# A change to a kernel

A Trainium2 kernel in raw Bass. Each change is traced through the code before it is run; then its result is given, and at the end why.

## The inputs

From the reference program:

~~~python
kernel_name = 'mk_adj_ffn_d1_adj_r2_26b363'
_drawn_inputs = setup_inputs
def setup_inputs(seed: int=0):
    np.random.seed(seed)
    _w = jnp.asarray
    def _rec_inputs():
        import jax
        import jax.numpy as jnp
        _gk = jax.random.key(seed)
        x = -0.0005207 + 1.001 * jax.random.normal(jax.random.fold_in(_gk, 1), (32, 256, 256), jnp.float32)
        _a = jax.random.bernoulli(jax.random.fold_in(_gk, 2), 0.015625, (32, 256, 256))
        adj = _a.astype(jnp.int32)
        return (x, adj)
    x, adj = _rec_inputs()
    def _L0_gnn_setup():
        import jax, jax.numpy as jnp
        import numpy as np
        NEG_INF = -1e+30
        NEG_SLOPE = 0.2
        key = jax.random.key(seed)
        k1, k2, k3, k4, k5 = jax.random.split(key, 5)
        B, N, D, H = (2, 1024, 256, 8)
        k = D // H
        return {'x': jax.random.normal(k1, (B, N, D), dtype=jnp.float32), 'A': jax.random.randint(k2, (B, N, N), 0, 2, dtype=jnp.int32), 'W_proj': jax.random.normal(k3, (D, D), dtype=jnp.float32) * (1.0 / np.sqrt(D)), 'W_att': jax.random.normal(k4, (H, 2 * k), dtype=jnp.float32) * (1.0 / np.sqrt(2 * k)), 'b_att': jax.random.normal(k5, (H,), dtype=jnp.float32) * 0.01}
    _L0_gnn_all = _L0_gnn_setup()
    _L0_gnn_in = {k: v for k, v in _L0_gnn_all.items() if k in ('W_proj', 'W_att', 'b_att')}
    del _L0_gnn_all
    def _L0_ffn_setup():
        import jax, jax.numpy as jnp
        import numpy as np
        B, C, IN_LEN, OUT_LEN, E, TOP_K, N_I = (1, 4096, 256, 256, 8, 2, 16)
        key = jax.random.key(seed)
        ks = jax.random.split(key, 8)
        w = lambda k, shape, sc=0.02: jax.random.normal(k, shape, dtype=jnp.float32) * sc
        return {'x': jax.random.normal(ks[0], (B, C, IN_LEN), dtype=jnp.float32), 'Ins_tk': jax.random.normal(ks[1], (B, N_I, OUT_LEN), dtype=jnp.float32), 'gate_w': w(ks[2], (IN_LEN, E)), 'expert_w': w(ks[3], (E, IN_LEN, OUT_LEN)), 'expert_b': jnp.zeros((E, OUT_LEN), dtype=jnp.float32), 'gamma_w': w(ks[4], (E, OUT_LEN)), 'beta_w': w(ks[5], (E, OUT_LEN, OUT_LEN)), 'rmod_w': w(ks[6], (OUT_LEN, E))}
    _L0_ffn_all = _L0_ffn_setup()
    _L0_ffn_in = {k: v for k, v in _L0_ffn_all.items() if k in ('Ins_tk', 'gate_w', 'expert_w', 'expert_b', 'gamma_w', 'beta_w', 'rmod_w')}
    del _L0_ffn_all
    return {'x': x, 'adj': adj, 'L0_gnn_W_proj': _L0_gnn_in['W_proj'], 'L0_gnn_W_att': _L0_gnn_in['W_att'], 'L0_gnn_b_att': _L0_gnn_in['b_att'], 'L0_ffn_Ins_tk': _L0_ffn_in['Ins_tk'], 'L0_ffn_gate_w': _L0_ffn_in['gate_w'], 'L0_ffn_expert_w': _L0_ffn_in['expert_w'], 'L0_ffn_expert_b': _L0_ffn_in['expert_b'], 'L0_ffn_gamma_w': _L0_ffn_in['gamma_w'], 'L0_ffn_beta_w': _L0_ffn_in['beta_w'], 'L0_ffn_rmod_w': _L0_ffn_in['rmod_w']}
def setup_inputs(seed=0):
    import zlib
    import numpy as np
    out = dict(_drawn_inputs(seed))
    spreads = {'L0_ffn_expert_b': (0.0, 0.8)}
    factors = {'L0_gnn_b_att': 22.269,
     'L0_ffn_Ins_tk': 2.781,
     'L0_ffn_gate_w': 3.451,
     'L0_ffn_expert_w': 8.0,
     'L0_ffn_gamma_w': 8.0,
     'L0_ffn_beta_w': 2.882,
     'L0_ffn_rmod_w': 6.505}
    for name, (base, spread) in spreads.items():
        noise = np.random.default_rng([zlib.crc32(name.encode()), seed]).standard_normal(out[name].shape)
        drawn = base * np.exp(spread * noise) if base else spread * noise
        out[name] = jnp.asarray(drawn.astype(out[name].dtype))
    for name, factor in factors.items():
        out[name] = (out[name] * factor).astype(out[name].dtype)
    return out
~~~

## The kernel

This version passes the check below. Parts that the changes do not touch are left out, as marked.

~~~python
from contextlib import ExitStack
import concourse.bass as bass
from concourse import mybir
F32 = mybir.dt.float32
F32R = mybir.dt.float32r
BF16 = mybir.dt.bfloat16
I32 = mybir.dt.int32
ALU = mybir.AluOpType
ACT = mybir.ActivationFunctionType
AX = mybir.AxisListType
P = 128
EPS = 1e-5
SLOPE = 0.2
MASKED = -1e30
SENTINEL = -3e38
BOUND = 30.0
AR = 2
RING = 8
PARTS = 3
LAG = 5
def program(nc, x, adj, W_proj, W_att, b_att, ins_tk, gate_w, expert_w, expert_b, gamma_t, beta_w, rmod_w, out):
    G, N, D = x.shape
    H, two_k = W_att.shape
    KH = two_k // 2
    E = gate_w.shape[1]
    NI = ins_tk.shape[1]
    T = N // P
    K = D // P
    HA = 2 * H
    X1 = KH + 1
    assert T == 2 and K == 2 and H * KH == D and D == N and E == 8 and G % 2 == 0
    row_dram = nc.dram_tensor("row_dram", [2, H * N], F32, kind="Internal").ap()
    with ExitStack() as ctx:
        def sb(name, shape, dt=F32):
            return ctx.enter_context(nc.sbuf_tensor(name, shape, dt))
        def bank(name, n=1):
            return ctx.enter_context(nc.psum_tensor(name, [P, 512] if n == 1 else [P, n, 512], F32))
        def sem(name):
            return ctx.enter_context(nc.semaphore(name))
        x_all = sb("x_all", [P, G, T, D])
        abc = x_all[:, RING:2 * RING].rearrange("p (b g) t d -> p b (g t d)", b=2)
        beta_sb = x_all[:, RING:2 * RING].rearrange("p (k g) t d -> p k (g t) d", k=K)
        ybuf = x_all[:, 2 * RING:2 * RING + 6]
        adj_ring = sb("adj_ring", [P, AR, T, N], I32)
        ident = sb("ident", [P, P])
        ident16 = sb("ident16", [P, P], BF16)
# ... lines 47 to 52 left out
        batt = sb("batt", [P, H])
# ... lines 54 to 58 left out
        Q = big[:, :, :, :].rearrange("p k e d -> p (k e d)").bitcast(BF16).rearrange("p (b u h i) -> p b u h i", b=2, u=T, h=H)
# ... lines 60 to 81 left out
        V = Vr[0:E, :]
# ... lines 83 to 95 left out
        fTh = sb("fTh", [P, 2, K, T, P], F32R)
        fTl = sb("fTl", [P, 2, K, T, P], F32R)
        xh1 = sb("xh1", [P, 2, T, H, X1])
        ab = sb("ab", [P, T, HA])
        asrc2 = sb("asrc2", [P, 2, T, H])
        negb = sb("negb", [P, 2, T, H])
        beta2 = sb("beta2", [P, T, H, 2])
        rho = sb("rho", [P, 2, T, H])
        mb = sb("mb", [P, T, T, P], BF16)
        mtn = sb("mtn", [P, 2, T, N], BF16)
        mt = sb("mt", [P, 2, T, N], BF16)
        arow = sb("arow", [H, N])
        xe = sb("xe", [P, T, H, 2, X1])
        xp = sb("xp", [P, 2, T, PARTS, H * 2 * X1], BF16)
# ... lines 110 to 145 left out
        yfold = sb("yfold", [P, 2, T, D])
        bT, bX, bS = bank("bT"), bank("bX"), bank("bS")
        bR = bank("bR", 2)
# ... lines 149 to 151 left out
        names = """id_zero id_one eye16 consts w_in att_in small_in exp_in beta_in watt_prod watt_sum wp_hi wp_lo
            insm_mm insm_sb mod_mm mod_sb diag gate_hi gate_lo exp_scaled exp_hi exp_lo bet_mm v_raw v_hi v_lo v_sel v_sb
            wsq_d wsq_mm bnd_max bnd_ok flag_d x_in adj_in"""
        fast_names = """a_stats a_mv a_var a_rstd a_xn a_xT a_hi a_lo a_xp a_ev a_src a_neg a_beta a_mb a_mT a_mneg a_rT a_row
            row_out abc_in b_q b_mt b_rho b_xe b_p0 b_r b_p1 b_p2 b_S b_Sb
            r_mm r_t0 r_n r_e r_ds r_rd r_o r_z r_x1
            c_stats c_mv c_var c_rstd c_xn c_xT c_hi c_lo c_lT c_lTs c_lb c_lg c_m8 c_vals c_lgm c_rep c_sel c_ex c_sum
            c_rec c_es c_cmb c_ch c_cl c_c3 c_cT c_cTs
# ... lines 160 to 165 left out
        s.update(zip(slow_names.split(), (s[n] for n in fast_names.split())))
        assert len(slow_names.split()) <= len(fast_names.split())
        def held(eng, name, value, const=("id_one", 2)):
            if isinstance(value, int):
                eng.wait_ge(s[name], value)
            else:
                register = eng.to_reg(value)
                eng.wait_ge(s[const[0]], const[1])
                eng.wait_ge(s[name], register)
        def fast_path(eng):
            eng.wait_ge(s["flag_d"], 1)
            return eng.value_load(flag[0:1, 0:1], min_val=0, max_val=1)
        def iterations(eng, body, end=G):
            def graphs(it):
                return [it - i if 0 <= it - i < G else None for i in range(LAG + 1)]
            for it in range(LAG + 1):
                body(it % 2, *graphs(it))
            with eng.Fori(LAG + 1, end, 2) as it:
                body(0, *(it - i for i in range(LAG + 1)))
                body(1, *(it + 1 - i for i in range(LAG + 1)))
            for it in range(end, G + LAG):
                body(it % 2, *graphs(it))
# ... lines 188 to 209 left out
            def body(par, a, b, r, c, d, f):
                if a is not None and not (isinstance(a, int) and a + 1 == G):
                    sp.wait_ge(s["x_in"], (a + 1) * 16)
                    load_x(a + 1, (a + 1) % RING)
                    sp.wait_ge(s["adj_in"], (a + 1) * 16)
                    if not isinstance(a, int) or a >= 1:
                        sp.wait_ge(s["a_mb"], a)
                    load_adj(a + 1, 1 - par)
                if a is not None:
                    sp.wait_ge(s["a_row"], a + 1)
                    if isinstance(a, int) and a == 0:
                        sp.wait_ge(s["bet_mm"], 1)
                    sp.dma_start(row_dram[par].rearrange("(h i) -> h i", h=H), arow[:, :]).then_inc(s["row_out"], 16)
                    sp.wait_ge(s["row_out"], (a + 1) * 16)
                    sp.dma_start(abc[:, par], row_dram[par].partition_broadcast(P)).then_inc(s["abc_in"], 16)
                if f is not None:
                    sp.wait_ge(s["f_fin"], f + 1)
                    sp.dma_start(out[f].rearrange("(p t) d -> p t d", t=T), acc2[:, 1 - par]).then_inc(s["f_out"], 16)
# ... lines 228 to 247 left out
        def _(pool):
# ... lines 249 to 269 left out
            def rsqrt(pre, g, m, v, o):
                held(pool, pre + "_mv", (g + 1) * T)
                pool.tensor_scalar(v[:, :], m[:, :, 1], EPS, 1.0, ALU.add, ALU.mult).then_inc(s[pre + "_var"], 1)
                pool.wait_ge(s[pre + "_var"], g + 1)
                pool.tensor_tensor(o[:, :], v[:, :], mhalf[:, :], ALU.pow).then_inc(s[pre + "_rstd"], 1)
            def fold(t, g, q, n):
                y = ybuf[:, 3 * t:3 * t + 3]
                if n == 0:
                    pool.wait_ge(s["d_act"], g * 6 + (3 if t == 0 else 5))
                    pool.tensor_tensor(y[:, 0], y[:, 0], y[:, 1], ALU.add).then_inc(s["d_pool"], 1)
                if n == 1:
                    pool.wait_ge(s["d_act"], g * 6 + (4 if t == 0 else 6))
                    pool.wait_ge(s["d_pool"], g * 6 + 3 * t + 1)
                    pool.tensor_tensor(y[:, 0], y[:, 0], y[:, 2], ALU.add).then_inc(s["d_pool"], 1)
                    pool.wait_ge(s["d_pool"], g * 6 + 3 * t + 2)
                    pool.tensor_tensor(yfold[:, q, t, :], y[:, 0, 0, :], y[:, 0, 1, :], ALU.add).then_inc(s["d_pool"], 1)
            def body(par, a, b, r, c, d, f):
                other = 1 - par
                xe_t = xe[:, :, :, :, :].rearrange("p t h c k -> p t (h c k)")
# ... lines 289 to 295 left out
                def quotient(t):
                    pool.wait_ge(s["r_rd"], r * T + t + 1)
                    pool.tensor_tensor(oo[:, t, :].rearrange("p (h k) -> p h k", h=H), nn[:, t, :, 0:KH],
                                       rden[:, t, :].unsqueeze(2).broadcast_to([P, H, KH]), ALU.mult).then_inc(s["r_o"], 1)
# ... lines 300 to 303 left out
                if b is not None:
                    weighed()
                if f is not None:
                    fold(1, f, other, 1)
                if r is not None:
                    quotient(0)
                if b is not None:
                    pool.wait_ge(s["b_p0"], b + 1)
                    pool.tensor_tensor(xe_t, xe_t, xp[:, other, :, 0, :], ALU.subtract).then_inc(s["b_r"], 1)
                if d is not None:
                    fold(0, d, par, 0)
                if b is not None:
                    pool.wait_ge(s["b_p1"], b + 1)
                    pool.tensor_tensor(xp[:, other, :, 2, :], xe_t, xp[:, other, :, 1, :], ALU.subtract).then_inc(s["b_p2"], 1)
                if r is not None:
                    quotient(1)
                if d is not None:
                    fold(0, d, par, 1)
                    fold(1, d, par, 0)
            with pool.If(fast_path(pool) == 1):
                iterations(pool, body)
            with pool.Else():
# ... lines 326 to 340 left out
        def _(act):
            act.preload_act_table(ACT.Exp)
            def body(par, a, b, r, c, d, f):
                other = 1 - par
                def scaled(k, y):
                    if d is None:
                        return
                    q, t = (k - 1) // T, (k - 1) % T
                    act.wait_ge(s["d_mm"], d * 9 + k + 1)
                    act.wait_ge(s["c_cmb"], d + 1)
                    if not (isinstance(d, int) and d == 0):
                        act.wait_ge(s["d_pool"], (d - 1) * 6 + 3 * (t + 1))
                    for i in range(2):
                        ins = act.activation(ybuf[:, y, i, :], bE[k % 3][:, i * D:(i + 1) * D], ACT.Copy,
                                             scale=cmb2[:, par, t, 2 * q + i:2 * q + i + 1])
                    ins.then_inc(s["d_act"], 1)
                def evacuate(t):
                    act.wait_ge(s["a_xp"], a * T + t + 1)
                    act.activation(xh1[:, par, t, :, 0:KH], bX[:, 0:D].rearrange("p (h k) -> p h k", h=H), ACT.Copy)
                    act.activation(ab[:, t, :], bX[:, D:D + HA], ACT.Copy).then_inc(s["a_ev"], 1)
                def part(i, ready):
                    act.wait_ge(s[ready], b + 1)
                    act.activation(xp[:, other, :, i, :], xe[:, :, :, :, :].rearrange("p t h c k -> p t (h c k)"),
                                   ACT.Copy).then_inc(s[f"b_p{i}"], 1)
                scaled(1, 0)
                if b is not None:
                    if not (isinstance(b, int) and b < 2):
                        act.wait_ge(s["r_t0"], (b - 1) * T)
                    act.wait_ge(s["a_neg"], b + 1)
                    act.activation(rho[:, other].rearrange("p t h -> p (t h)"), asrc2[:, other].rearrange("p t h -> p (t h)"),
                                   ACT.Exp, scale=1.0 - SLOPE).then_inc(s["b_rho"], 1)
                if a is not None:
                    act.wait_ge(s["a_xT"], a + 1)
                    act.activation(xTh[:, :, :, :].rearrange("p k t n -> p (k t n)"), bT[:, :], ACT.Copy).then_inc(s["a_hi"], 1)
                if b is not None:
                    part(0, "b_xe")
                scaled(2, 3)
                if a is not None:
                    evacuate(0)
                if c is not None:
                    act.wait_ge(s["c_xT"], c + 1)
                    act.activation(fTh[:, other].rearrange("p k t n -> p (k t n)"), bT[:, :], ACT.Copy).then_inc(s["c_hi"], 1)
                if a is not None:
                    act.wait_ge(s["a_mT"], a + 1)
                    act.activation(mtn[:, par].rearrange("p u i -> p (u i)"), bS[:, 0:N].bitcast(BF16), ACT.Copy,
                                   scale=-1.0).then_inc(s["a_mneg"], 1)
                scaled(3, 1)
                if a is not None:
                    evacuate(1)
                if b is not None:
                    part(1, "b_r")
                if c is not None:
                    act.wait_ge(s["c_lT"], c + 1)
                    act.activation(lgT[:, :], bS[0:E, 0:N], ACT.Copy).then_inc(s["c_lTs"], 1)
                if a is not None:
                    act.wait_ge(s["a_ev"], (a + 1) * T)
                    act.activation(beta2[:, :, :, 0], ab[:, :, H:HA], ACT.Exp)
                    act.activation(beta2[:, :, :, 1], ab[:, :, H:HA], ACT.Exp, scale=SLOPE).then_inc(s["a_beta"], 1)
                    act.wait_ge(s["a_rT"], a + 1)
                    if not (isinstance(a, int) and a == 0):
                        act.wait_ge(s["row_out"], a * 16)
                    act.activation(arow[:, :], bS[0:H, 0:N], ACT.Copy).then_inc(s["a_row"], 1)
                if b is not None:
                    act.wait_ge(s["b_S"], b + 1)
                    act.activation(sbc[:, other, :], bX[:, 0:D], ACT.Copy).then_inc(s["b_Sb"], 1)
                scaled(5, 2)
                if c is not None:
                    act.wait_ge(s["c_lgm"], c + 1)
                    act.activation(ex[:, :, :].rearrange("p t e -> p (t e)"), lgm[:, :, :].rearrange("p t e -> p (t e)"),
                                   ACT.Exp).then_inc(s["c_ex"], 1)
                scaled(6, 4)
                if c is not None:
                    act.wait_ge(s["c_cT"], c + 1)
                    act.activation(cT3[:, other].rearrange("e t n -> e (t n)"), bS[0:3 * E, 0:N], ACT.Copy).then_inc(s["c_cTs"], 1)
                scaled(8, 5)
            with act.If(fast_path(act) == 1):
                iterations(act, body)
            with act.Else():
# ... lines 419 to 438 left out
        def _(dve):
# ... lines 440 to 489 left out
            def v_rows():
# ... lines 491 to 498 left out
                dve.wait_ge(s["v_sel"], 1)
                dve.scalar_tensor_tensor(V3[:, :], Vh[:, :].bitcast(F32), rowsel[:, 0:1], Vl[:, :], ALU.mult, ALU.add).then_inc(s["v_sb"], 1)
            def body(par, a, b, r, c, d, f):
                other = 1 - par
                def targets(h):
                    if b is None:
                        return
                    if h == 0:
                        dve.wait_ge(s["abc_in"], (b + 1) * 16)
                        dve.wait_ge(s["a_mneg"], b + 1)
                    for u in range(T):
                        dve.scalar_tensor_tensor(Q[:, other, u, h, :], abc[:, other, h * N:(h + 1) * N],
                                                 negb[:, other, u, h:h + 1], mtn[:, other, u, :], ALU.is_gt, ALU.mult).then_inc(s["b_q"], 1)
                def experts(k, last):
                    if d is None:
                        return
                    q, t = (k - 1) // T, (k - 1) % T
                    dve.wait_ge(s["d_mm"], d * 9 + k + 1)
                    dve.wait_ge(s["d_dve"], d * 3 + 1)
                    dve.scalar_tensor_tensor(acc2[:, par, t, :], bE[k % 3][:, 0:D], cmb2[:, par, t, 2 * q:2 * q + 1],
                                             acc2[:, par, t, :], ALU.mult, ALU.add).then_inc(s["d_link"], 1)
                    dve.wait_ge(s["d_link"], d * 2 + last)
                    dve.scalar_tensor_tensor(acc2[:, par, t, :], bE[k % 3][:, D:2 * D], cmb2[:, par, t, 2 * q + 1:2 * q + 2],
                                             acc2[:, par, t, :], ALU.mult, ALU.add).then_inc(s["d_dve"], 1)
                def row_sums(t):
                    if r is None:
                        return
                    i = r * T + t + 1
                    sums = bR[:, :, 0:H // 2 * 2 * X1].rearrange("p f (h c) -> p f h c", c=2 * X1)
                    halves = nt[:, t].rearrange("p (f h) k -> p f h k", f=2)
                    dve.wait_ge(s["r_mm"], i)
                    dve.wait_ge(s["b_rho"], r + 1)
                    dve.tensor_tensor(halves, sums[:, :, :, 0:X1],
                                      rho[:, par, t, :].rearrange("p (f h) -> p f h", f=2).unsqueeze(3).broadcast_to([P, 2, H // 2, X1]),
                                      ALU.mult).then_inc(s["r_t0"], 1)
                    dve.wait_ge(s["r_t0"], i)
                    dve.tensor_tensor(nn[:, t].rearrange("p (f h) k -> p f h k", f=2), sums[:, :, :, X1:2 * X1], halves,
                                      ALU.subtract).then_inc(s["r_n"], 1)
                def row_weights(t):
                    if r is None:
                        return
                    i = r * T + t + 1
                    dve.wait_ge(s["r_n"], i)
                    dve.tensor_scalar(emp[:, t, :], nn[:, t, 0, KH:X1], 0.0, None, ALU.is_equal).then_inc(s["r_e"], 1)
                    dve.wait_ge(s["r_e"], i)
                    dve.tensor_scalar(dsum[:, t, :], nn[:, t, :, KH], emp[:, t, :], None, ALU.add).then_inc(s["r_ds"], 1)
                    dve.wait_ge(s["r_ds"], i)
                    dve.reciprocal(rden[:, t, :], dsum[:, t, :]).then_inc(s["r_rd"], 1)
                def row_out(t):
                    if r is None:
                        return
                    i = r * T + t + 1
                    dve.wait_ge(s["r_o"], i)
                    dve.wait_ge(s["b_Sb"], r + 1)
                    dve.scalar_tensor_tensor(oo[:, t, :], sbc[:, par, :], emp[:, t, :], oo[:, t, :], ALU.mult, ALU.add).then_inc(s["r_z"], 1)
                    dve.wait_ge(s["r_z"], i)
                    dve.scalar_tensor_tensor(x_all[:, r % RING, t, :], oo[:, t, :], 0.0, x_all[:, r % RING, t, :], ALU.max,
                                             ALU.add).then_inc(s["r_x1"], 1)
                def statistics(g, ready, rows, st, m, pre):
                    held(dve, ready, rows)
                    for t in range(T):
                        dve.bn_stats(st[:, t, :], x_all[:, g % RING, t, :]).then_inc(s[pre + "_stats"], 1)
                    held(dve, pre + "_stats", (g + 1) * T)
                    for t in range(T):
                        dve.bn_aggr(m[:, t, :], st[:, t, :]).then_inc(s[pre + "_mv"], 1)
                def normalise(g, to, m, rs, pre):
                    dve.wait_ge(s[pre + "_rstd"], g + 1)
                    for t in range(T):
                        dve.tensor_scalar(to[:, t, :], x_all[:, g % RING, t, :], m[:, t, 0:1], rs[:, t:t + 1], ALU.subtract,
                                          ALU.mult).then_inc(s[pre + "_xn"], 1)
                def lower(g, hi, lo, pre):
                    dve.wait_ge(s[pre + "_hi"], g + 1)
                    dve.tensor_tensor(lo.rearrange("p k t n -> p (k t n)"), bT[:, :],
                                      hi.rearrange("p k t n -> p (k t n)").bitcast(F32), ALU.subtract).then_inc(s[pre + "_lo"], 1)
                def neighbour_mask():
                    dve.wait_ge(s["adj_in"], (a + 1) * 16)
                    for t in range(T):
                        ins = dve.tensor_scalar(mb[:, t], adj_ring[:, par, t, :].rearrange("p (q u) -> p u q", u=T), 0, None, ALU.is_gt)
                    ins.then_inc(s["a_mb"], 1)
                def source_terms():
                    dve.wait_ge(s["a_ev"], (a + 1) * T)
                    dve.tensor_tensor(asrc2[:, par], ab[:, :, 0:H], batt[:, :].unsqueeze(1).broadcast_to([P, T, H]),
                                      ALU.add).then_inc(s["a_src"], 1)
                    dve.tensor_scalar(negb[:, par], ab[:, :, H:HA], -1.0, None, ALU.mult).then_inc(s["a_neg"], 1)
                def base():
                    dve.wait_ge(s["d_mm"], d * 9 + 1)
                    if not (isinstance(d, int) and d <= 1):
                        dve.wait_ge(s["f_out"], (d - 1) * 16)
                    dve.tensor_tensor(acc2[:, par], bE[0][:, :].rearrange("p (t d) -> p t d", t=T), x_all[:, d % RING],
                                      ALU.add).then_inc(s["d_dve"], 1)
# ... lines 589 to 622 left out
                    statistics(c, "r_x1", (c + 1) * T, stats2, mv2, "c")
                if b is not None:
                    dve.wait_ge(s["a_mneg"], b + 1)
                    dve.tensor_scalar(mt[:, other], mtn[:, other], -1.0, None, ALU.mult).then_inc(s["b_mt"], 1)
                if a is not None:
                    normalise(a, xn, mv, rstd, "a")
                if c is not None:
                    normalise(c, xf, mv2, rstd2, "c")
                if a is not None:
                    neighbour_mask()
                targets(0)
                if d is not None:
                    base()
                if a is not None:
                    lower(a, xTh[:, :, :, :], xTl[:, :, :, :], "a")
                row_sums(0)
                row_weights(0)
                targets(1)
                if c is not None:
                    lower(c, fTh[:, other], fTl[:, other], "c")
                row_out(0)
                targets(2)
                if a is not None:
                    source_terms()
                if f is not None:
                    dve.wait_ge(s["d_pool"], (f + 1) * 6)
                    dve.wait_ge(s["d_dve"], (f + 1) * 3)
                    dve.tensor_tensor(acc2[:, other], acc2[:, other], yfold[:, other], ALU.add).then_inc(s["f_fin"], 1)
                targets(3)
                targets(4)
                experts(4, 1)
                row_sums(1)
                row_weights(1)
                targets(5)
                if c is not None:
                    best_two()
                targets(6)
                if c is not None:
                    combine()
                row_out(1)
                experts(7, 2)
                targets(7)
                if isinstance(a, int) and a == 0:
                    expert_parts()
                    v_rows()
# ... lines 668 to 775 left out
        def _(pe):
# ... lines 777 to 807 left out
            def body(par, a, b, r, c, d, f):
# ... lines 809 to 814 left out
                def chunk(k):
                    if d is None:
                        return
                    freed = {0: ("d_act", 5, 1), 1: ("d_dve", 3, 1), 2: ("d_act", 6, 1), 3: ("d_dve", 1, 0),
                             4: ("d_act", 1, 0), 5: ("d_act", 2, 0), 6: ("d_act", 3, 0), 7: ("d_dve", 2, 0), 8: ("d_act", 4, 0)}
                    name, count, back = freed[k]
                    if not (back and isinstance(d, int) and d == 0):
                        pe.wait_ge(s[name], (d - back) * (3 if name == "d_dve" else 6) + count)
                    if k == 0:
                        if isinstance(d, int) and d == 0:
                            pe.wait_ge(s["v_sb"], 1)
# ... lines 826 to 837 left out
                def neighbours(t, half):
                    if r is None:
                        return
                    if t == 0 and half == 0:
                        pe.wait_ge(s["b_q"], (r + 1) * T * H)
                        pe.wait_ge(s["b_p2"], r + 1)
                    if half == 0 and not (isinstance(r, int) and r * T + t == 0):
                        pe.wait_ge(s["r_n"], r * T + t)
# ... lines 846 to 851 left out
                                          start=at + u + i == 0, stop=False, skip_group_check=True)
                    for u in range(T):
                        for i in range(PARTS):
                            mm = pe.matmul(bR[:, half, 0:H * X1].rearrange("p (h c) -> p h c", c=2 * X1)[:, :, X1:2 * X1],
                                           mt[:, par, u, t * P:(t + 1) * P],
                                           xp[:, par, u, i, half * H * X1:(half + 1) * H * X1].rearrange("p (h c) -> p h c", c=2 * X1)[:, :, X1:2 * X1],
                                           start=False, stop=u == T - 1 and i == PARTS - 1, skip_group_check=True)
                    if half == 1:
                        mm.then_inc(s["r_mm"], 1)
# ... lines 861 to 868 left out
                    mm.then_inc(s[done], 1)
                def mask_turned():
                    pe.wait_ge(s["a_mb"], a + 1)
                    if c is not None and not (isinstance(c, int) and c == 0):
                        pe.wait_ge(s["c_cTs"], c)
                    elif not (isinstance(a, int) and a == 0):
                        pe.wait_ge(s["a_row"], a)
                    for u in range(T):
                        for t in range(T):
                            mm = pe.transpose(bS[:, 0:N].bitcast(BF16)[:, (u * T + t) * P:(u * T + t + 1) * P], mb[:, t, u, :], ident16[:, :])
                    mm.then_inc(s["a_mT"], 1)
                def logits():
                    if a is not None:
                        pe.wait_ge(s["a_mneg"], a + 1)
                    else:
                        pe.wait_ge(s["c_cTs"], c)
                    if isinstance(c, int) and c == 0:
                        pe.wait_ge(s["gate_lo"], 1)
                    pe.wait_ge(s["c_lo"], c + 1)
# ... lines 888 to 890 left out
                def source_rows():
                    pe.wait_ge(s["a_src"], a + 1)
                    if c is not None:
                        held(pe, "c_lTs", c + 1)
                    else:
                        held(pe, "a_mneg", a + 1)
                    for t in range(T):
                        mm = pe.transpose(bS[0:H, t * P:(t + 1) * P], asrc2[:, par, t, :], ident[:, :])
                    mm.then_inc(s["a_rT"], 1)
                def node_mean():
                    if a is not None:
# ... lines 902 to 915 left out
                if a is not None:
                    pe.wait_ge(s["a_lo"], a + 1)
                    if not (isinstance(a, int) and a <= 1):
                        pe.wait_ge(s["b_Sb"], a - 1)
                    projection(0)
                if c is not None:
                    turn(bT, c, xf, "c_xn", "c_xT")
                if a is not None:
                    mask_turned()
                chunk(3)
                if a is not None:
                    pe.wait_ge(s["a_ev"], a * T + 1)
                    projection(1)
                if c is not None:
# ... lines 930 to 932 left out
                    source_rows()
                chunk(4)
                neighbours(1, 1)
                if c is not None:
                    if a is not None:
                        held(pe, "a_row", a + 1)
                    held(pe, "c_lTs", c + 1)
                    for t in range(T):
                        mm = pe.transpose(bS[:, t * E:(t + 1) * E], lgT[:, t * P:(t + 1) * P], ident[0:E, 0:E])
# ... lines 942 to 1021 left out
_INS = ["x", "adj", "L0_gnn_W_proj", "L0_gnn_W_att", "L0_gnn_b_att", "L0_ffn_Ins_tk", "L0_ffn_gate_w",
        "L0_ffn_expert_w", "L0_ffn_expert_b", "L0_ffn_gamma_w", "L0_ffn_beta_w", "L0_ffn_rmod_w"]
def kernel(**inputs):
# ... lines 1025 to 1029 left out
    for name in _INS:
# ... lines 1031 to 1033 left out
        args.append(nc.dram_tensor(f"in_{name}", a.shape, mybir.dt.from_np(a.dtype), kind="ExternalInput").ap())
    out = nc.dram_tensor("out", arrays["in_x"].shape, F32, kind="ExternalOutput").ap()
# ... lines 1036 to 1039 left out
~~~

## The check

Each version is built for the chip and then run in the instruction-level simulator with its race detector on. The run must end, and the outputs must be finite and agree with the reference within bounds. A version can fail by a data race, a semaphore race, a deadlock, NaN or inf, wrong values, a read of memory that it has not written, or a refusal by the build. The simulator fills memory that was never written with NaN and refuses most reads of bytes that still belong to an earlier tile.

## Change 1, to the kernel above

~~~diff
--- before.py
+++ after.py
@@ -40,7 +40,8 @@
         x_all = sb("x_all", [P, G, T, D])
         abc = x_all[:, RING:2 * RING].rearrange("p (b g) t d -> p b (g t d)", b=2)
         beta_sb = x_all[:, RING:2 * RING].rearrange("p (k g) t d -> p k (g t) d", k=K)
-        ybuf = x_all[:, 2 * RING:2 * RING + 6]
+        ybuf = x_all[:, 2 * RING:2 * RING + 4]
+        tb = x_all[:, 2 * RING + 4:2 * RING + 8].rearrange("p g t d -> p (g t d)").bitcast(BF16).rearrange("p (u h i) -> p u h i", u=T, h=H)
         adj_ring = sb("adj_ring", [P, AR, T, N], I32)
         ident = sb("ident", [P, P])
         ident16 = sb("ident16", [P, P], BF16)
@@ -96,14 +97,13 @@
         fTh = sb("fTh", [P, 2, K, T, P], F32R)
         fTl = sb("fTl", [P, 2, K, T, P], F32R)
         xh1 = sb("xh1", [P, 2, T, H, X1])
-        ab = sb("ab", [P, T, HA])
+        ab = sb("ab", [P, 2, T, HA])
         asrc2 = sb("asrc2", [P, 2, T, H])
-        negb = sb("negb", [P, 2, T, H])
         beta2 = sb("beta2", [P, T, H, 2])
         rho = sb("rho", [P, 2, T, H])
         mb = sb("mb", [P, T, T, P], BF16)
         mtn = sb("mtn", [P, 2, T, N], BF16)
-        mt = sb("mt", [P, 2, T, N], BF16)
+        thr = sb("thr", [P, T, N], BF16)
         arow = sb("arow", [H, N])
         xe = sb("xe", [P, T, H, 2, X1])
         xp = sb("xp", [P, 2, T, PARTS, H * 2 * X1], BF16)
@@ -152,8 +152,8 @@
         names = """id_zero id_one eye16 consts w_in att_in small_in exp_in beta_in watt_prod watt_sum wp_hi wp_lo
             insm_mm insm_sb mod_mm mod_sb diag gate_hi gate_lo exp_scaled exp_hi exp_lo bet_mm v_raw v_hi v_lo v_sel v_sb
             wsq_d wsq_mm bnd_max bnd_ok flag_d x_in adj_in"""
-        fast_names = """a_stats a_mv a_var a_rstd a_xn a_xT a_hi a_lo a_xp a_ev a_src a_neg a_beta a_mb a_mT a_mneg a_rT a_row
-            row_out abc_in b_q b_mt b_rho b_xe b_p0 b_r b_p1 b_p2 b_S b_Sb
+        fast_names = """a_stats a_mv a_var a_rstd a_xn a_xT a_hi a_lo a_xp a_ev a_src a_beta a_mb a_mT a_mneg a_rT a_row
+            row_out abc_in b_q b_thr b_t b_rho b_xe b_p0 b_r b_p1 b_p2 b_S b_Sb
             r_mm r_t0 r_n r_e r_ds r_rd r_o r_z r_x1
             c_stats c_mv c_var c_rstd c_xn c_xT c_hi c_lo c_lT c_lTs c_lb c_lg c_m8 c_vals c_lgm c_rep c_sel c_ex c_sum
             c_rec c_es c_cmb c_ch c_cl c_c3 c_cT c_cTs
@@ -272,17 +272,12 @@
                 pool.tensor_scalar(v[:, :], m[:, :, 1], EPS, 1.0, ALU.add, ALU.mult).then_inc(s[pre + "_var"], 1)
                 pool.wait_ge(s[pre + "_var"], g + 1)
                 pool.tensor_tensor(o[:, :], v[:, :], mhalf[:, :], ALU.pow).then_inc(s[pre + "_rstd"], 1)
-            def fold(t, g, q, n):
-                y = ybuf[:, 3 * t:3 * t + 3]
-                if n == 0:
-                    pool.wait_ge(s["d_act"], g * 6 + (3 if t == 0 else 5))
-                    pool.tensor_tensor(y[:, 0], y[:, 0], y[:, 1], ALU.add).then_inc(s["d_pool"], 1)
-                if n == 1:
-                    pool.wait_ge(s["d_act"], g * 6 + (4 if t == 0 else 6))
-                    pool.wait_ge(s["d_pool"], g * 6 + 3 * t + 1)
-                    pool.tensor_tensor(y[:, 0], y[:, 0], y[:, 2], ALU.add).then_inc(s["d_pool"], 1)
-                    pool.wait_ge(s["d_pool"], g * 6 + 3 * t + 2)
-                    pool.tensor_tensor(yfold[:, q, t, :], y[:, 0, 0, :], y[:, 0, 1, :], ALU.add).then_inc(s["d_pool"], 1)
+            def fold(t, g, q):
+                y = ybuf[:, 2 * t:2 * t + 2]
+                pool.wait_ge(s["d_act"], g * 4 + 3 + t)
+                pool.tensor_tensor(y[:, 0], y[:, 0], y[:, 1], ALU.add).then_inc(s["d_pool"], 1)
+                pool.wait_ge(s["d_pool"], g * 4 + 2 * t + 1)
+                pool.tensor_tensor(yfold[:, q, t, :], y[:, 0, 0, :], y[:, 0, 1, :], ALU.add).then_inc(s["d_pool"], 1)
             def body(par, a, b, r, c, d, f):
                 other = 1 - par
                 xe_t = xe[:, :, :, :, :].rearrange("p t h c k -> p t (h c k)")
@@ -304,22 +299,19 @@
                 if b is not None:
                     weighed()
                 if f is not None:
-                    fold(1, f, other, 1)
+                    fold(1, f, other)
                 if r is not None:
                     quotient(0)
                 if b is not None:
                     pool.wait_ge(s["b_p0"], b + 1)
                     pool.tensor_tensor(xe_t, xe_t, xp[:, other, :, 0, :], ALU.subtract).then_inc(s["b_r"], 1)
-                if d is not None:
-                    fold(0, d, par, 0)
                 if b is not None:
                     pool.wait_ge(s["b_p1"], b + 1)
                     pool.tensor_tensor(xp[:, other, :, 2, :], xe_t, xp[:, other, :, 1, :], ALU.subtract).then_inc(s["b_p2"], 1)
                 if r is not None:
                     quotient(1)
                 if d is not None:
-                    fold(0, d, par, 1)
-                    fold(1, d, par, 0)
+                    fold(0, d, par)
             with pool.If(fast_path(pool) == 1):
                 iterations(pool, body)
             with pool.Else():
@@ -349,7 +341,7 @@
                     act.wait_ge(s["d_mm"], d * 9 + k + 1)
                     act.wait_ge(s["c_cmb"], d + 1)
                     if not (isinstance(d, int) and d == 0):
-                        act.wait_ge(s["d_pool"], (d - 1) * 6 + 3 * (t + 1))
+                        act.wait_ge(s["d_pool"], (d - 1) * 4 + 2 * (t + 1))
                     for i in range(2):
                         ins = act.activation(ybuf[:, y, i, :], bE[k % 3][:, i * D:(i + 1) * D], ACT.Copy,
                                              scale=cmb2[:, par, t, 2 * q + i:2 * q + i + 1])
@@ -357,34 +349,43 @@
                 def evacuate(t):
                     act.wait_ge(s["a_xp"], a * T + t + 1)
                     act.activation(xh1[:, par, t, :, 0:KH], bX[:, 0:D].rearrange("p (h k) -> p h k", h=H), ACT.Copy)
-                    act.activation(ab[:, t, :], bX[:, D:D + HA], ACT.Copy).then_inc(s["a_ev"], 1)
+                    act.activation(ab[:, par, t, :], bX[:, D:D + HA], ACT.Copy).then_inc(s["a_ev"], 1)
                 def part(i, ready):
                     act.wait_ge(s[ready], b + 1)
                     act.activation(xp[:, other, :, i, :], xe[:, :, :, :, :].rearrange("p t h c k -> p t (h c k)"),
                                    ACT.Copy).then_inc(s[f"b_p{i}"], 1)
+                def crossings(pair):
+                    if b is None:
+                        return
+                    if pair == 0:
+                        act.wait_ge(s["abc_in"], (b + 1) * 16)
+                    if not (isinstance(b, int) and b == 0):
+                        act.wait_ge(s["b_q"], (b - 1) * 4 + pair + 1)
+                    for h in (2 * pair, 2 * pair + 1):
+                        for u in range(T):
+                            ins = act.activation(tb[:, u, h, :], abc[:, other, h * N:(h + 1) * N], ACT.Identity,
+                                                 bias=ab[:, other, u, H + h:H + h + 1])
+                    ins.then_inc(s["b_t"], 1)
                 scaled(1, 0)
                 if b is not None:
                     if not (isinstance(b, int) and b < 2):
                         act.wait_ge(s["r_t0"], (b - 1) * T)
-                    act.wait_ge(s["a_neg"], b + 1)
+                    act.wait_ge(s["a_src"], b + 1)
                     act.activation(rho[:, other].rearrange("p t h -> p (t h)"), asrc2[:, other].rearrange("p t h -> p (t h)"),
                                    ACT.Exp, scale=1.0 - SLOPE).then_inc(s["b_rho"], 1)
+                crossings(0)
                 if a is not None:
                     act.wait_ge(s["a_xT"], a + 1)
                     act.activation(xTh[:, :, :, :].rearrange("p k t n -> p (k t n)"), bT[:, :], ACT.Copy).then_inc(s["a_hi"], 1)
                 if b is not None:
                     part(0, "b_xe")
-                scaled(2, 3)
+                scaled(2, 2)
                 if a is not None:
                     evacuate(0)
                 if c is not None:
                     act.wait_ge(s["c_xT"], c + 1)
                     act.activation(fTh[:, other].rearrange("p k t n -> p (k t n)"), bT[:, :], ACT.Copy).then_inc(s["c_hi"], 1)
-                if a is not None:
-                    act.wait_ge(s["a_mT"], a + 1)
-                    act.activation(mtn[:, par].rearrange("p u i -> p (u i)"), bS[:, 0:N].bitcast(BF16), ACT.Copy,
-                                   scale=-1.0).then_inc(s["a_mneg"], 1)
-                scaled(3, 1)
+                crossings(1)
                 if a is not None:
                     evacuate(1)
                 if b is not None:
@@ -394,25 +395,29 @@
                     act.activation(lgT[:, :], bS[0:E, 0:N], ACT.Copy).then_inc(s["c_lTs"], 1)
                 if a is not None:
                     act.wait_ge(s["a_ev"], (a + 1) * T)
-                    act.activation(beta2[:, :, :, 0], ab[:, :, H:HA], ACT.Exp)
-                    act.activation(beta2[:, :, :, 1], ab[:, :, H:HA], ACT.Exp, scale=SLOPE).then_inc(s["a_beta"], 1)
+                    act.activation(beta2[:, :, :, 0], ab[:, par, :, H:HA], ACT.Exp)
+                    act.activation(beta2[:, :, :, 1], ab[:, par, :, H:HA], ACT.Exp, scale=SLOPE).then_inc(s["a_beta"], 1)
                     act.wait_ge(s["a_rT"], a + 1)
                     if not (isinstance(a, int) and a == 0):
                         act.wait_ge(s["row_out"], a * 16)
                     act.activation(arow[:, :], bS[0:H, 0:N], ACT.Copy).then_inc(s["a_row"], 1)
+                    act.wait_ge(s["a_mT"], a + 1)
+                    act.activation(mtn[:, par].rearrange("p u i -> p (u i)"), bS[:, 0:N].bitcast(BF16), ACT.Copy,
+                                   scale=-1.0).then_inc(s["a_mneg"], 1)
+                crossings(2)
                 if b is not None:
                     act.wait_ge(s["b_S"], b + 1)
                     act.activation(sbc[:, other, :], bX[:, 0:D], ACT.Copy).then_inc(s["b_Sb"], 1)
-                scaled(5, 2)
+                crossings(3)
+                scaled(5, 1)
                 if c is not None:
                     act.wait_ge(s["c_lgm"], c + 1)
                     act.activation(ex[:, :, :].rearrange("p t e -> p (t e)"), lgm[:, :, :].rearrange("p t e -> p (t e)"),
                                    ACT.Exp).then_inc(s["c_ex"], 1)
-                scaled(6, 4)
                 if c is not None:
                     act.wait_ge(s["c_cT"], c + 1)
                     act.activation(cT3[:, other].rearrange("e t n -> e (t n)"), bS[0:3 * E, 0:N], ACT.Copy).then_inc(s["c_cTs"], 1)
-                scaled(8, 5)
+                scaled(8, 3)
             with act.If(fast_path(act) == 1):
                 iterations(act, body)
             with act.Else():
@@ -500,31 +505,29 @@
                 dve.scalar_tensor_tensor(V3[:, :], Vh[:, :].bitcast(F32), rowsel[:, 0:1], Vl[:, :], ALU.mult, ALU.add).then_inc(s["v_sb"], 1)
             def body(par, a, b, r, c, d, f):
                 other = 1 - par
-                def targets(h):
+                def targets(pair):
                     if b is None:
                         return
-                    if h == 0:
-                        dve.wait_ge(s["abc_in"], (b + 1) * 16)
-                        dve.wait_ge(s["a_mneg"], b + 1)
-                    for u in range(T):
-                        dve.scalar_tensor_tensor(Q[:, other, u, h, :], abc[:, other, h * N:(h + 1) * N],
-                                                 negb[:, other, u, h:h + 1], mtn[:, other, u, :], ALU.is_gt, ALU.mult).then_inc(s["b_q"], 1)
-                def experts(k, last):
+                    dve.wait_ge(s["b_t"], b * 4 + pair + 1)
+                    dve.wait_ge(s["b_thr"], b + 1)
+                    dve.tensor_tensor(Q[:, other, :, 2 * pair:2 * pair + 2, :], tb[:, :, 2 * pair:2 * pair + 2, :],
+                                      thr[:, :, :].unsqueeze(2).broadcast_to([P, T, 2, N]), ALU.is_le).then_inc(s["b_q"], 1)
+                def experts(k, number, before):
                     if d is None:
                         return
                     q, t = (k - 1) // T, (k - 1) % T
                     dve.wait_ge(s["d_mm"], d * 9 + k + 1)
-                    dve.wait_ge(s["d_dve"], d * 3 + 1)
+                    dve.wait_ge(s["d_dve"], d * 5 + before)
                     dve.scalar_tensor_tensor(acc2[:, par, t, :], bE[k % 3][:, 0:D], cmb2[:, par, t, 2 * q:2 * q + 1],
                                              acc2[:, par, t, :], ALU.mult, ALU.add).then_inc(s["d_link"], 1)
-                    dve.wait_ge(s["d_link"], d * 2 + last)
+                    dve.wait_ge(s["d_link"], d * 4 + number - 1)
                     dve.scalar_tensor_tensor(acc2[:, par, t, :], bE[k % 3][:, D:2 * D], cmb2[:, par, t, 2 * q + 1:2 * q + 2],
                                              acc2[:, par, t, :], ALU.mult, ALU.add).then_inc(s["d_dve"], 1)
                 def row_sums(t):
                     if r is None:
                         return
                     i = r * T + t + 1
-                    sums = bR[:, :, 0:H // 2 * 2 * X1].rearrange("p f (h c) -> p f h c", c=2 * X1)
+                    sums = bR[:, :, 0:H * X1].rearrange("p f (h c) -> p f h c", c=2 * X1)
                     halves = nt[:, t].rearrange("p (f h) k -> p f h k", f=2)
                     dve.wait_ge(s["r_mm"], i)
                     dve.wait_ge(s["b_rho"], r + 1)
@@ -577,9 +580,8 @@
                     ins.then_inc(s["a_mb"], 1)
                 def source_terms():
                     dve.wait_ge(s["a_ev"], (a + 1) * T)
-                    dve.tensor_tensor(asrc2[:, par], ab[:, :, 0:H], batt[:, :].unsqueeze(1).broadcast_to([P, T, H]),
+                    dve.tensor_tensor(asrc2[:, par], ab[:, par, :, 0:H], batt[:, :].unsqueeze(1).broadcast_to([P, T, H]),
                                       ALU.add).then_inc(s["a_src"], 1)
-                    dve.tensor_scalar(negb[:, par], ab[:, :, H:HA], -1.0, None, ALU.mult).then_inc(s["a_neg"], 1)
                 def base():
                     dve.wait_ge(s["d_mm"], d * 9 + 1)
                     if not (isinstance(d, int) and d <= 1):
@@ -623,45 +625,45 @@
                     statistics(c, "r_x1", (c + 1) * T, stats2, mv2, "c")
                 if b is not None:
                     dve.wait_ge(s["a_mneg"], b + 1)
-                    dve.tensor_scalar(mt[:, other], mtn[:, other], -1.0, None, ALU.mult).then_inc(s["b_mt"], 1)
+                    if not (isinstance(b, int) and b == 0):
+                        dve.wait_ge(s["b_q"], b * 4)
+                    dve.tensor_scalar(thr[:, :, :], mtn[:, other], 1.0, -3e38, ALU.add, ALU.mult).then_inc(s["b_thr"], 1)
                 if a is not None:
                     normalise(a, xn, mv, rstd, "a")
                 if c is not None:
                     normalise(c, xf, mv2, rstd2, "c")
                 if a is not None:
                     neighbour_mask()
-                targets(0)
                 if d is not None:
                     base()
                 if a is not None:
                     lower(a, xTh[:, :, :, :], xTl[:, :, :, :], "a")
                 row_sums(0)
                 row_weights(0)
-                targets(1)
+                targets(0)
                 if c is not None:
                     lower(c, fTh[:, other], fTl[:, other], "c")
                 row_out(0)
-                targets(2)
                 if a is not None:
                     source_terms()
                 if f is not None:
-                    dve.wait_ge(s["d_pool"], (f + 1) * 6)
-                    dve.wait_ge(s["d_dve"], (f + 1) * 3)
+                    dve.wait_ge(s["d_pool"], (f + 1) * 4)
+                    dve.wait_ge(s["d_dve"], (f + 1) * 5)
                     dve.tensor_tensor(acc2[:, other], acc2[:, other], yfold[:, other], ALU.add).then_inc(s["f_fin"], 1)
-                targets(3)
-                targets(4)
-                experts(4, 1)
+                experts(3, 2, 1)
+                targets(1)
+                experts(4, 3, 1)
                 row_sums(1)
                 row_weights(1)
-                targets(5)
+                targets(2)
                 if c is not None:
                     best_two()
-                targets(6)
+                targets(3)
                 if c is not None:
                     combine()
                 row_out(1)
-                experts(7, 2)
-                targets(7)
+                experts(6, 4, 3)
+                experts(7, 5, 2)
                 if isinstance(a, int) and a == 0:
                     expert_parts()
                     v_rows()
@@ -815,11 +817,11 @@
                 def chunk(k):
                     if d is None:
                         return
-                    freed = {0: ("d_act", 5, 1), 1: ("d_dve", 3, 1), 2: ("d_act", 6, 1), 3: ("d_dve", 1, 0),
-                             4: ("d_act", 1, 0), 5: ("d_act", 2, 0), 6: ("d_act", 3, 0), 7: ("d_dve", 2, 0), 8: ("d_act", 4, 0)}
+                    freed = {0: ("d_dve", 4, 1), 1: ("d_dve", 5, 1), 2: ("d_act", 4, 1), 3: ("d_dve", 1, 0),
+                             4: ("d_act", 1, 0), 5: ("d_act", 2, 0), 6: ("d_dve", 2, 0), 7: ("d_dve", 3, 0), 8: ("d_act", 3, 0)}
                     name, count, back = freed[k]
                     if not (back and isinstance(d, int) and d == 0):
-                        pe.wait_ge(s[name], (d - back) * (3 if name == "d_dve" else 6) + count)
+                        pe.wait_ge(s[name], (d - back) * (5 if name == "d_dve" else 4) + count)
                     if k == 0:
                         if isinstance(d, int) and d == 0:
                             pe.wait_ge(s["v_sb"], 1)
@@ -839,7 +841,7 @@
                     if r is None:
                         return
                     if t == 0 and half == 0:
-                        pe.wait_ge(s["b_q"], (r + 1) * T * H)
+                        pe.wait_ge(s["b_q"], (r + 1) * 4)
                         pe.wait_ge(s["b_p2"], r + 1)
                     if half == 0 and not (isinstance(r, int) and r * T + t == 0):
                         pe.wait_ge(s["r_n"], r * T + t)
@@ -852,9 +854,9 @@
                                           start=at + u + i == 0, stop=False, skip_group_check=True)
                     for u in range(T):
                         for i in range(PARTS):
-                            mm = pe.matmul(bR[:, half, 0:H * X1].rearrange("p (h c) -> p h c", c=2 * X1)[:, :, X1:2 * X1],
-                                           mt[:, par, u, t * P:(t + 1) * P],
-                                           xp[:, par, u, i, half * H * X1:(half + 1) * H * X1].rearrange("p (h c) -> p h c", c=2 * X1)[:, :, X1:2 * X1],
+                            mm = pe.matmul(bR[:, half, 0:H * X1].rearrange("p (h c) -> p h c", c=2 * X1)[:, :, 0:X1],
+                                           mtn[:, par, u, t * P:(t + 1) * P],
+                                           xp[:, par, u, i, half * H * X1:(half + 1) * H * X1].rearrange("p (h c) -> p h c", c=2 * X1)[:, :, 0:X1],
                                            start=False, stop=u == T - 1 and i == PARTS - 1, skip_group_check=True)
                     if half == 1:
                         mm.then_inc(s["r_mm"], 1)
@@ -869,19 +871,16 @@
                     mm.then_inc(s[done], 1)
                 def mask_turned():
                     pe.wait_ge(s["a_mb"], a + 1)
-                    if c is not None and not (isinstance(c, int) and c == 0):
-                        pe.wait_ge(s["c_cTs"], c)
-                    elif not (isinstance(a, int) and a == 0):
-                        pe.wait_ge(s["a_row"], a)
+                    pe.wait_ge(s["a_row"], a + 1)
                     for u in range(T):
                         for t in range(T):
                             mm = pe.transpose(bS[:, 0:N].bitcast(BF16)[:, (u * T + t) * P:(u * T + t + 1) * P], mb[:, t, u, :], ident16[:, :])
                     mm.then_inc(s["a_mT"], 1)
                 def logits():
-                    if a is not None:
-                        pe.wait_ge(s["a_mneg"], a + 1)
+                    if not (isinstance(c, int) and c == 0):
+                        pe.wait_ge(s["c_cTs"], c)
                     else:
-                        pe.wait_ge(s["c_cTs"], c)
+                        pe.wait_ge(s["a_mneg"], a)
                     if isinstance(c, int) and c == 0:
                         pe.wait_ge(s["gate_lo"], 1)
                     pe.wait_ge(s["c_lo"], c + 1)
@@ -892,8 +891,8 @@
                     pe.wait_ge(s["a_src"], a + 1)
                     if c is not None:
                         held(pe, "c_lTs", c + 1)
-                    else:
-                        held(pe, "a_mneg", a + 1)
+                    elif a:
+                        pe.wait_ge(s["a_mneg"], a)
                     for t in range(T):
                         mm = pe.transpose(bS[0:H, t * P:(t + 1) * P], asrc2[:, par, t, :], ident[:, :])
                     mm.then_inc(s["a_rT"], 1)
@@ -920,8 +919,6 @@
                     projection(0)
                 if c is not None:
                     turn(bT, c, xf, "c_xn", "c_xT")
-                if a is not None:
-                    mask_turned()
                 chunk(3)
                 if a is not None:
                     pe.wait_ge(s["a_ev"], a * T + 1)
@@ -933,9 +930,11 @@
                     source_rows()
                 chunk(4)
                 neighbours(1, 1)
+                if a is not None:
+                    mask_turned()
                 if c is not None:
                     if a is not None:
-                        held(pe, "a_row", a + 1)
+                        held(pe, "a_mneg", a + 1)
                     held(pe, "c_lTs", c + 1)
                     for t in range(T):
                         mm = pe.transpose(bS[:, t * E:(t + 1) * E], lgT[:, t * P:(t + 1) * P], ident[0:E, 0:E])
~~~

### Trace

1. Hunks in order.
   - `ybuf` becomes `x_all` slots 16..19, and `tb` takes slots 20..23 as bf16.
   - `ab` is doubled, `negb` and `mt` go, `thr` comes.
   - Semaphores: `a_neg` and `b_mt` out, `b_thr` and `b_t` in.
   - Pool `fold`: two slots per t, `d_pool` 4 per graph, `d_act` 4 per graph.
   - ACT: `crossings(pair)` writes `tb`; `mtn` copy moves after `a_row`; `scaled` keeps k=1,2,5,8.
   - DVE: `targets(pair)` is one `tensor_tensor`; `experts` runs k=3,4,6,7; `thr` is computed; `row_sums` slice is rewritten.
   - PE: the `freed` table, `b_q` count, `mtn` with columns 0:X1 in bR, `mask_turned` after `neighbours(1, 1)`, new bS waits in `mask_turned`, `logits`, `source_rows` and the `lgT` transposes.

2. Space. `tb` needs 2·8·256 = 4096 bf16 = 8192 bytes; four slots hold 4·2·256·4 = 8192 bytes. Graph loads use `(a + 1) % RING`, slots 0..7; `abc` holds 8..15. The ranges are disjoint. Aliases in left-out lines cannot be checked. Elsewhere SBUF shrinks.

3. Does the algebra survive? Formerly Q = -1 on masked positives; column 1 added `mt`, giving the negative sum, and column 0 held minus the positive sum. Now `thr = (mtn + 1) * -3e38`: -0 for an edge, -3e38 otherwise. Q = 1 where an edge has `abc + ab <= 0`. Column 1 is the negative sum; column 0 is negative minus all, which is minus the positive sum. `nn` = column 1 − rho·column 0, the same quantity. Rounding the sum to bf16 keeps its sign, and -3e38 fits bf16. An empty row still gives exact zero for `emp`. The cancellation residue multiplies rho·beta, no larger than the true term when all scores are negative. The values agree.

4. Legality. `thr[...].unsqueeze(2).broadcast_to([P, T, 2, N])` has three free dimensions. The Trainium skill gives the two-tensor form three 3-D patterns; `sums[:, :, :, 0:X1]` in `row_sums` already has three unmergeable free dimensions on the same instruction. `ACT.Identity` takes a `[P,1]` fp32 bias, and the skill lists identity as filler in every table set, so Exp stays loaded. All new operands are in SBUF. `H // 2 * 2 * X1` equals `H * X1`.

5. Does every (q,t) of the experts appear once? ACT: k=1 (0,0), 2 (0,1), 5 (2,0), 8 (3,1). DVE: 3 (1,0), 4 (1,1), 6 (2,1), 7 (3,0). All eight occur. `ybuf` slots: k=1→0, 5→1, 2→2, 8→3, so t=0 owns 0..1 and t=1 owns 2..3.

6. Counts. `d_act`: k=1→1, 2→2, 5→3, 8→4; `fold` waits `g*4 + 3 + t`, correct. `d_pool`: t=0 gives 1,2 and t=1 gives 3,4; the inner waits are `g*4+1` and `g*4+3`. ACT waits `(d-1)*4 + 2*(t+1)`, the second add of that t. `d_dve`: base 1, then 2,3,4,5. `experts(6,4,3)` follows k=4 on t=1; `experts(7,5,2)` follows k=3 on t=0. `d_link` waits are 1,2,3,4, matching `number - 1`.

7. bE banks. Chunk 3 follows base (`d_dve` 1); 4 follows scaled 1 (`d_act` 1); 5 follows scaled 2; 6 follows experts 3 (`d_dve` 2); 7 follows experts 4 (3); 8 follows scaled 5 (`d_act` 3). Next graph: 0 follows experts 6 (4), 1 follows experts 7 (5), 2 follows scaled 8 (`d_act` 4). Each bank's last reader is the one named.

8. Is `mtn[:, par]` overwritten while PE reads it? At trip `it`, PE reads graph it-2 and ACT writes graph it, same parity: the riskiest new access. ACT writes after `act.wait_ge(s["a_mT"], a + 1)`, and `mask_turned` stands after `neighbours(1, 1)`. The skill states that matmuls complete in program order, so the printed last neighbour matmul is finished. DVE's `thr` read of the same half was a trip earlier; `mask_turned` waits `a_mb`, which DVE raises after it. For the read side, PE's `b_q` wait reaches DVE's `a_mneg` wait.

9. `mb` is now read late. DVE rewrites it in `neighbour_mask` of the next trip, after waiting `a_mneg` at `b + 1`, which follows the transposes of that graph. The edge exists from trip 1.

10. bS at trip 3: a=3, c=0. `logits` waits `a_mneg >= 3`, graph 2's copy. `source_rows` waits `c_lTs >= 1`, `mask_turned` waits `a_row >= 4`, the `lgT` transposes wait `a_mneg >= 4`. At trip 10, c=7: `logits` waits `c_cTs >= 7`, raised by the previous trip's last printed bS read. Trips 1 and 2 have c None and wait `a_mneg >= a`; at trip 0 `a_src` lies behind ACT and DVE setup. At trips 32..34, a is None and the `c_cTs` wait holds.

11. `tb`, `thr`, `ab`, `abc`. ACT rewrites a pair of `tb` after `b_q >= (b-1)*4 + pair + 1`, and DVE reads after `b_t >= b*4 + pair + 1`. `thr` is rewritten after `b_q >= b*4` and read after `b_thr`. `ab[:, other]` was written in the previous trip, where ACT waited `a_ev >= (a+1)*T`; it is rewritten in the next trip, in `evacuate`, after ACT's `a_xp` wait. DVE's read of it is covered by ACT's `a_src` wait. SP overwrites `abc[:, par]` after `a_row`, an ACT instruction behind all crossings of the earlier graph; that also keeps one `abc_in` transfer outstanding ahead of each crossing wait. Q of the same parity was last read before `r_mm`, awaited by `row_sums(1)` one trip earlier.

12. Deadlock, middle trip. ACT `crossings` wait only for the previous graph's `b_q` and for `abc_in`. ACT's `a_mT` wait needs PE through `neighbours(1, 1)`: chunk 4 needs `d_act` 1 (already issued), `source_rows` needs `a_src`, and neighbours need `r_n` from `row_sums(0)`. DVE reaches `source_terms` with `evacuate(1)` only, and `row_out(0)` with `quotient(0)`. `experts(4)` needs chunk 4, behind `source_rows`, already served. `targets(2)` needs `crossings(2)` after `a_mneg`, which needs nothing later on DVE.

13. Does `targets(3)` before `combine` close a cycle through `b_S`? ACT formerly waited `b_S` before `c_ex`, and printed ACT order still does. `combine` and `node_mean` are left out; the normalisation needing `c_ex` already lay behind `b_S`, so no printed line makes the mean depend on `combine`. Chunks 6 and 7 need only experts 3 and 4, earlier on DVE. Pool's final fold waits `d_act` 3, no later than before.

14. Removed names. `a_neg`, `b_mt`, `negb` and `mt` have no remaining printed use; left-out lines cannot be checked. The list length is unchanged, so the assertion stands.

15. Weighing. The riskiest access, the `mtn` half shared by PE and ACT, is closed by the `a_mT` wait after the moved transposes. No failure follows from the printed lines; unseen aliases and references remain as residual risk. The version is expected to pass.

Verdict before the run: it passes the check (chance of passing: 84 in 100).

### Result

The version passed the check.

## Why change 1 passed

A near version failed with a data race:

~~~text
RaceCondition: Single-core race (core 0)
READ(mtn) without proper synchronization with prior op WRITE(mtn) which is Activation instruction #48, but this READ is only synchronized with Activation instructions through #47.
Prior Instruction I-745 : ACT Activation wait:S[a_mT]>=3 out=[dt.bfloat16@mtn_set:[[1024, 128], [1, 512]]] in=[dt.bfloat16@bS_set:[[1024, 128], [1, 512]], 0, -1, 0] func=ActivationFunctionType.Copy  update:S[a_mneg]++1
[cut]
~~~

From that version to this one (the hunks that bear on the fault; 2 others are left out):

~~~diff
--- before.py
+++ after.py
@@ -386,8 +386,4 @@
                     act.wait_ge(s["c_xT"], c + 1)
                     act.activation(fTh[:, other].rearrange("p k t n -> p (k t n)"), bT[:, :], ACT.Copy).then_inc(s["c_hi"], 1)
-                if a is not None:
-                    act.wait_ge(s["a_mT"], a + 1)
-                    act.activation(mtn[:, par].rearrange("p u i -> p (u i)"), bS[:, 0:N].bitcast(BF16), ACT.Copy,
-                                   scale=-1.0).then_inc(s["a_mneg"], 1)
                 crossings(1)
                 if a is not None:
@@ -406,4 +402,7 @@
                         act.wait_ge(s["row_out"], a * 16)
                     act.activation(arow[:, :], bS[0:H, 0:N], ACT.Copy).then_inc(s["a_row"], 1)
+                    act.wait_ge(s["a_mT"], a + 1)
+                    act.activation(mtn[:, par].rearrange("p u i -> p (u i)"), bS[:, 0:N].bitcast(BF16), ACT.Copy,
+                                   scale=-1.0).then_inc(s["a_mneg"], 1)
                 crossings(2)
                 if b is not None:
@@ -896,6 +892,6 @@
                     if c is not None:
                         held(pe, "c_lTs", c + 1)
-                    else:
-                        held(pe, "a_mneg", a + 1)
+                    elif a:
+                        pe.wait_ge(s["a_mneg"], a)
                     for t in range(T):
                         mm = pe.transpose(bS[0:H, t * P:(t + 1) * P], asrc2[:, par, t, :], ident[:, :])
@@ -924,6 +920,4 @@
                 if c is not None:
                     turn(bT, c, xf, "c_xn", "c_xT")
-                if a is not None:
-                    mask_turned()
                 chunk(3)
                 if a is not None:
@@ -937,7 +931,9 @@
                 chunk(4)
                 neighbours(1, 1)
+                if a is not None:
+                    mask_turned()
                 if c is not None:
                     if a is not None:
-                        held(pe, "a_row", a + 1)
+                        held(pe, "a_mneg", a + 1)
                     held(pe, "c_lTs", c + 1)
                     for t in range(T):
~~~

The change makes PE read `mtn[:, par]` directly in `neighbours`, where it used to read `mt`. At trip `it`, PE reads graph it-2 while ACT writes graph it into the same half.

One chain keeps this safe. `mask_turned()` now stands after `neighbours(1, 1)`, its last transpose raises `a_mT`, and ACT runs `act.wait_ge(s["a_mT"], a + 1)` before the copy. Matmuls complete in program order (skill page), so every neighbour matmul has finished by then.

In the near version `mask_turned()` stood before `chunk(3)`, so `a_mT` came before some neighbour matmuls. The message names the write with `wait:S[a_mT]>=3`: graph 2, half 0, at trip 2, when PE reads graph 0 from half 0. The cut message does not name the reader. Likely it is a neighbour matmul issued before `source_rows`, whose wait there was `a_mneg` at a + 1. A later matmul such as `neighbours(1, 1)` would be ordered after the write but would read graph 2's mask (not run).

The kernel before the change was protected because PE read `mt`, which DVE wrote one trip later than `mtn`, so the half in use was not rewritten in that trip. The rule, that a buffer may be rewritten only after its last reader, comes from the message and the code.

On a chip. No chip run of this version is shown, and a pass in the simulator leaves that open.

The trace in hindsight. The forecast was right, and step 8 decided it: it named the shared `mtn` half and the `a_mT` wait after the moved transposes.

Step 12 is false in "DVE reaches `source_terms` with `evacuate(1)` only". Before it DVE also waits for `b_t` in `targets(0)`, `a_hi` and `c_hi` in `lower`, and `r_mm` in `row_sums(0)`. None of these printed waits closes a cycle.

Step 13 rested on the left-out `combine` and `node_mean`. Steps 2 and 14 left unseen aliases and uses open. The pass settles all three for the simulator, and also the build's acceptance of the operands in step 4.

To carry over. When a change lets a second engine read a two-half buffer directly, find the trip in which the same half is rewritten and check that the writer's wait is raised after that engine's last read, not by an earlier instruction in its queue.
